# A change to a kernel

A Trainium2 kernel in raw Bass. Each change is traced through the code before it is run; then its result is given, and at the end why.

## The inputs

From the reference program:

~~~python
kernel_name = 'mk_metaformer_d2_conv_nchw384_r4_8709e0'
~~~

The reference program's inputs, by name, type and shape:

~~~text
x: float32 [4, 96, 56, 56]
L0_conv_w_v: float32 [96, 1, 3, 3]
L0_conv_b_v: float32 [96]
L0_conv_w_q: float32 [96, 1, 3, 3]
L0_conv_b_q: float32 [96]
L0_conv_w_k: float32 [96, 1, 3, 3]
L0_conv_b_k: float32 [96]
L0_conv_w_off1: float32 [96, 1, 3, 3]
L0_conv_b_off1: float32 [96]
L0_conv_ln_g: float32 [96]
L0_conv_ln_b: float32 [96]
L0_conv_w_off2: float32 [2, 96]
L0_conv_w_out: float32 [96, 96]
L0_ffn_gate_w: float32 [96, 4]
L0_ffn_gate_b: float32 [4]
L0_ffn_w1: float32 [4, 96, 384]
L0_ffn_b1: float32 [4, 384]
L0_ffn_w2: float32 [4, 384, 96]
L0_ffn_b2: float32 [4, 96]
L1_conv_w77: float32 [96, 1, 7, 7]
L1_conv_b77: float32 [96]
L1_conv_w53: float32 [96, 1, 5, 3]
L1_conv_b53: float32 [96]
L1_conv_w35: float32 [96, 1, 3, 5]
L1_conv_b35: float32 [96]
L1_conv_w7w: float32 [96, 1, 1, 7]
L1_conv_w7h: float32 [96, 1, 7, 1]
L1_conv_w5w: float32 [96, 1, 1, 5]
L1_conv_w5h: float32 [96, 1, 5, 1]
L1_ffn_gate_w: float32 [96, 4]
L1_ffn_gate_b: float32 [4]
L1_ffn_w1: float32 [4, 96, 384]
L1_ffn_b1: float32 [4, 384]
L1_ffn_w2: float32 [4, 384, 96]
L1_ffn_b2: float32 [4, 96]
~~~

## The kernel

This version passes the check below. Parts that the changes do not touch are left out, as marked.

~~~python
import math
from collections import namedtuple
from contextlib import ExitStack
import concourse.bass as bass
from concourse import mybir
F32 = mybir.dt.float32
F32R = mybir.dt.float32r
I32 = mybir.dt.int32
U32 = mybir.dt.uint32
ALU = mybir.AluOpType
ACT = mybir.ActivationFunctionType
AX_X = mybir.AxisListType.X
NB, C, SIDE = 4, 96, 56
PIX = SIDE * SIDE
KSIDE = SIDE // 2
POINTS = KSIDE * KSIDE
E, HID = 4, 384
SCALE = 32 ** -0.5
SUB = 2 * SIDE
NSUB = 4
TILE = NSUB * SUB
TILES = PIX // TILE
SUBS = TILES * NSUB
CHUNKS = E * HID // 128
CPE = HID // 128
G = 3
Q = 4
QPIX = PIX // Q
QROWS = SIDE // Q
QPTS = POINTS // Q
HPTS = QPTS // 2
GQ = 2 * Q
VBLK = QPIX // SUB
YCOL = QPIX // 2
PAD_A, PAD_C = 1, 3
ROWS_A = QROWS + 2 * PAD_A
CG = 6
CGROUPS = C // CG
# ... lines 39 to 41 left out
K_IN, K_OUT = CG * BAND, CG * QROWS
XCOLS = BANDS * SIDE
T_OWN, T_PIX, T_ATT = 4, 5, 7
FILLS = CGROUPS // 2
FILL_STEP, FILL_CHUNK, FILL_PITCH, FILL_MM = 4, 2, 7, 3
LN_C_EPS, LN_T_EPS, TOPK_EPS = 1e-6, 1e-5, 1e-9
LN_EPS = {"c": LN_C_EPS, "f": LN_T_EPS}
# ... lines 49 to 55 stand in the diff
NORM_SLOT = {0: ("a", 2), 1: ("c", 0), 2: ("a", 3), 3: ("c", 1), 4: ("c", 2), 5: ("c", 3)}
ATTN_SLOT = {2: 0, 3: 2}
CONV_SLOT = [1, 3, 4, 5]
LEAD = 15
START_JOBS = {0: [("a0", 0), ("a0", 1)], 1: [("a0", 2), ("a0", 3)], 2: [("a0", 4), ("a0", 5)],
# ... lines 61 to 68 stand in the diff
for _slot, _p in STEPS:
    if _slot < 0:
        _todo = [(what[0], int(what[1]), tile) for what, tile in START_JOBS.get(_p, [])]
    elif _p <= 2:
# ... lines 73 to 85 left out
for _i, _step in enumerate(STEPS):
    LATE[_step] = [job for job in JOBS[STEPS[_i - 1]] if job.place == 1] if _i > 0 else []
# ... lines 88 to 104 stand in the diff
        if 0 <= i < FILLS * FILL_PITCH:
            return b, i // FILL_PITCH, i % FILL_PITCH
    return None, None, None
def metaformer_kernel(nc, a, out):
    with ExitStack() as ctx:
# ... lines 110 to 113 left out
        def sem(name):
            return ctx.enter_context(nc.semaphore(name))
        def scratch(name, shape):
            return nc.dram_tensor(name, shape, F32, kind="Internal").ap()
        norm = {"a": scratch("norm_a", (NB, C, (SIDE + 2 * PAD_A) * SIDE)),
                "c": scratch("norm_c", (NB, SIDE + 2 * PAD_C, C, SIDE))}
        pad = {"a": PAD_A, "c": PAD_C}
        x_in = a["x"].rearrange("b c h w -> b c (h w)")
        x_attn = scratch("x_attn", (NB + 1, C, PIX))[1:NB + 1]
# ... lines 123 to 129 stand in the diff
        ln_src = {"a": x_in, "c": x_ffn0}
        ffn_src = [(x_attn, x_conv)[l][b] for l, b in FFN]
# ... lines 132 to 135 left out
        zeros = sb("zeros", [128, PAD_C * SIDE])
# ... lines 137 to 195 left out
        xq = x_mem[:, 0:G * ROWS_A * SIDE].rearrange("p (g n) -> p g n", g=G)
        xt = x_mem[0:K_IN, :].rearrange("p (r g x) -> p r g x", g=CGROUPS, r=BANDS)
        vq_mem = sb("vq_mem", [128, 2 * G * QPIX])
        value = vq_mem[:, 0:G * QPIX].rearrange("p (g n) -> p g n", g=G)
        query = vq_mem[:, G * QPIX:2 * G * QPIX].rearrange("p (g n) -> p g n", g=G)
        kon_mem = sb("kon_mem", [128, 2 * G * QPTS + 4 * 2 * G * 128])
        key = kon_mem[:, 0:G * QPTS].rearrange("p (g n) -> p g n", g=G)
        off = kon_mem[:, G * QPTS:2 * G * QPTS].rearrange("p (g n) -> p g n", g=G)
# ... lines 204 to 208 left out
        pixels = pix_mem[0:SUB, :]
        v_tok = pixels[:, 0:VBLK * Q * C].rearrange("p (q j c) -> p q j c", j=VBLK, q=Q)
# ... lines 211 to 225 left out
        m2 = sb("m2", [128, G, Q * C])
        rows_w = m2[0:32, :, :].rearrange("p g n -> p (g n)")[:, 0:CONV_W]
        res_mem = sb("res_mem", [128, CGROUPS * XCOLS])
        x_res = res_mem[0:C, 0:PIX]
# ... lines 230 to 237 left out
        h_ps = [bank(f"h_ps{i}") for i in range(H_BANKS)]
        y_ps = [bank(f"y_ps{i}") for i in range(Y_BANKS)]
        lt_ps, lb_ps, lg_ps, at_ps = bank("lt_ps"), bank("lb_ps"), bank("lg_ps"), bank("at_ps")
# ... lines 241 to 244 left out
        taps_spread = sem("taps_spread")
        taps_set = sem("taps_set")
        w1_split = sem("w1_split")
        pool_set = sem("pool_set")
        pads_done = {k: sem(f"pads_done_{k}") for k in "ac"}
        wexp_ps = sem("wexp_ps")
        w_out_spread = sem("w_out_spread")
        wexp_done = sem("wexp_done")
        wc_done = sem("wc_done")
# ... lines 254 to 270 left out
        norm_st = {(k, b, i): sem(f"norm_st_{k}{b}{i}") for k in "ac" for b in range(NB) for i in range(2)}
# ... lines 272 to 285 left out
        xq_ld = sem("xq_ld")
        a_step = sem("a_step")
        at_full = sem("at_full")
        at_free = sem("at_free")
# ... lines 290 to 295 left out
        values_st = sem("values_st")
# ... lines 297 to 299 left out
        attn_st = [sem(f"attn_st{q}") for q in range(Q)]
        acc_ld = [sem(f"acc_ld{i}") for i in range(PARTS)]
        xt_ld = sem("xt_ld")
        conv_st = [sem(f"conv_st{b}") for b in range(NB)]
# ... lines 304 to 310 stand in the diff
        at_order = [("attn", 0), ("attn", 1), ("attn", 2), ("gen", 0), ("conv", 0), ("attn", 3), ("gen", 1),
                    ("conv", 1), ("conv", 2), ("conv", 3)]
# ... lines 313 to 327 stand in the diff
                at = FILL_STEP * CHUNKS + FILL_CHUNK + FILL_PITCH * (FILLS // PARTS * (piece + 1) - 1) + 5
                ahead, p = divmod(at // CHUNKS, TILES)
                CONV_STORE[CONV_SLOT[b] + ahead, p] = b, piece
                ACC_LOAD[CONV_SLOT[b], 3 + piece] = b, piece
        def norm_stores(norm, parity, tiles=TILES):
            return 16 * sum(job.norm == norm and job.n % 2 == parity and job.tile < tiles for job in PLACED)
        def f_count(job):
            return TILES * job.image + job.tile
        def ring(tau):
# ... lines 337 to 342 stand in the diff
            sp.dma_start(ident[:, :], a["c_ident"]).then_inc(ident_ld, 16)
            sp.wait_ge(pool_set, 2)
            def zero_pads(k):
                n = pad[k] * SIDE
                for edge in range(2):
                    if k == "a":
                        dst = norm[k][:, :, edge * (n + PIX):edge * (n + PIX) + n].rearrange("b c n -> c b n")
                    else:
                        rows = slice(edge * (PAD_C + SIDE), edge * (PAD_C + SIDE) + PAD_C)
                        dst = norm[k][:, rows].rearrange("b y c x -> b (y c x)").rearrange("b (c n) -> c b n", c=C)
                    sp.dma_start(dst, zeros[0:C, 0:n].unsqueeze(1).broadcast_to([C, NB, n])).then_inc(pads_done[k], 16)
            def const(dst, src):
                sp.dma_start(dst, src).then_inc(const_ld, 16)
# ... lines 356 to 368 left out
            def load_norm(n):
# ... lines 370 to 377 left out
                else:
                    u = job.image
                    src = ffn_src[u]
# ... lines 381 to 386 left out
                sp.dma_start(ln_x[n % 2][:, :], src[:, tile_cols(job.tile)]).then_inc(ln_loaded[n % 2], 16)
            def store_norm(job):
                if job.kind == "c":
                    k, b = job.norm
                    at = job.tile * TILE + pad[k] * SIDE
                    sp.wait_ge(ln_moved, job.n + 1)
                    if k == "a":
                        dst, src = norm[k][b][:, at:at + TILE], ln_cm[job.n % 2][:, :]
                    else:
# ... lines 396 to 402 stand in the diff
                    sp.wait_ge(a_step, A_ALL * b)
# ... lines 404 to 413 stand in the diff
                    if b == 0:
                        sp.wait_ge(pads_done["c"], 16 * 2)
                    else:
                        sp.wait_ge(at_free, AT["conv", b - 1] + FILLS)
                for i in range(2):
                    sp.wait_ge(norm_st["c", b, i], norm_stores(("c", b), i, BAND_TILES[r]))
# ... lines 420 to 439 left out
            def load_acc(b, part):
                if part == 0:
                    sp.wait_ge(ffn_st[SLOT[0, b]], 16 * TILES)
                    if b % 2 == 0:
                        sp.wait_ge(at_free, AT["attn", b + b // 2] + AT_USES)
                    else:
                        for q in range(Q):
                            sp.wait_ge(attn_st[q], 16 * NB)
# ... lines 448 to 452 left out
            def store_conv(b, part):
                sp.wait_ge(at_free, AT["conv", b] + FILLS // PARTS * (part + 1))
# ... lines 455 to 457 left out
            def load_taps():
                sp.wait_ge(wc_done, 1)
                with nc.allow_non_contiguous_dma("small"):
                    sp.dma_start(wc_dram.rearrange("(g c) n -> c g n", g=G), w_c[0::Q]).then_inc(wc_st, 16)
                    sp.dma_start(bc_dram.rearrange("(g c) -> c g", g=G), b_c[0::Q, 0]).then_inc(wc_st, 16)
# ... lines 463 to 469 left out
                            .then_inc(toep_ld, 16)
# ... lines 471 to 484 stand in the diff
                sp.dma_start(x_attn[b][:, cols], x_res[:, cols]).then_inc(attn_st[q], 16)
            load_norm(0)
            load_norm(1)
# ... lines 488 to 541 stand in the diff
                if (slot, p) == (0, 5):
                    load_taps()
                if u is not None:
# ... lines 545 to 556 left out
        def _(act):
            act.sem_inc(gelu_done, H_BANKS)
            def load(dst, src):
                act.dma_start(dst, src).then_inc(taps_ld, 16)
# ... lines 561 to 601 left out
            def take_off(b, h):
                full(b, AT_OFF + h)
                act.copy(off_t[:, h, :], at_ps[0:HPTS, 0:G * 128]).then_inc(at_free, 1)
            def take_value(b, j):
                full(b, AT_VAL + j)
                act.copy(v_tok[:, :, j, :].rearrange("p q c -> p c q"),
                         at_ps[0:SUB, 0:G * 128].rearrange("p (c q) -> p c q", q=Q)).then_inc(at_free, 1)
            def take_key(b, h):
                full(b, AT_KEY + h)
                act.copy(key_t[:, h, :], at_ps[0:HPTS, 0:G * 128]).then_inc(at_free, 1)
            def take_kv(b):
# ... lines 613 to 618 left out
                ins.then_inc(at_free, 1)
            def take_m2(b, g):
                full(b, AT_M2 + g)
                act.copy(m2[:, g, :], at_ps[:, 0:Q * C]).then_inc(at_free, 1)
# ... lines 623 to 625 left out
            def tanh_pos(b):
                act.wait_ge(o_step, O_STEPS * b + 10)
                act.activation(o_pos[:, :, :], o_pos[:, :, :], ACT.Tanh).then_inc(o_tanh, 1)
# ... lines 629 to 631 left out
            def take_gates(u):
# ... lines 633 to 635 left out
                act.copy(g_tr[:, :], lg_ps[0:SE, 128:128 + SUB]).then_inc(g_moved, 1)
# ... lines 637 to 660 stand in the diff
                        act.wait_ge(h_full, CHUNKS * k + c + 1)
                        act.wait_ge(hid_used, CHUNKS * k + c + 1)
                        act.activation(hidden[c % HID_RING][:, :], h_ps[c % H_BANKS][:, 0:TILE], ACT.Gelu,
# ... lines 664 to 669 left out
                    for job in JOBS[slot, p]:
                        if slot < 0 and c == LEAD_APPLY[job.place] or slot >= 0 and c == APPLY and job.place == 0:
# ... lines 672 to 678 stand in the diff
                    if p == 0 and c == 3 and u is not None:
                        take_gates(u)
                if (slot, p) == (-1, 2):
                    act.wait_ge(taps_spread, 1)
                    act.copy(all_w[:, :], at_ps[:, 0:CONV_W]).then_inc(taps_set, 1)
        N_CONST, N_TAPS = const_count[0], taps_count[0]
        @block.gpsimd
        def _(pool):
            pool.memset(zeros[:, :], 0.0).then_inc(pool_set, 1)
# ... lines 688 to 692 left out
            def scale_rows(job):
# ... lines 694 to 697 left out
                pool.tensor_tensor(ln_rstd[n % 2][:, :], ln_ve[n % 2][:, :], minus_half[0:SUB, 0:NSUB], ALU.pow)\
                    .then_inc(ln_scale, 1)
            def scale_off(b):
                pool.wait_ge(o_var, b + 1)
# ... lines 702 to 736 stand in the diff
                    pe.matmul(at_ps[:, 0:C], w_out_q[:, g * 128:(g + 1) * 128], ident[0:C, 0:C],
                              start=True, stop=True).then_inc(wexp_ps, 1)
                pe.wait_ge(wexp_done, G)
            def turn_in(job):
# ... lines 741 to 744 left out
                for s in range(NSUB):
                    last = pe.transpose(lt_ps[0:SUB, s * C:(s + 1) * C], ln_x[n % 2][:, s * SUB:(s + 1) * SUB],
                                        ident[0:C, 0:C])
                last.then_inc(ln_turned, 1)
            def turn_back(job):
# ... lines 750 to 755 left out
                last.then_inc(ln_back, 1)
            def scores(job):
# ... lines 758 to 765 left out
                last.then_inc(scored, 1)
            def second(k, l, c):
                e, j = c // CPE, c % CPE
                pe.wait_ge(gelu_done, H_BANKS + CHUNKS * k + c + 1)
# ... lines 770 to 773 left out
            def first(k, l, c):
                pe.wait_ge(gelu_done, CHUNKS * k + c + 1)
# ... lines 776 to 780 left out
            def use(b, i):
                if AT["attn", b] + i > 0:
                    pe.wait_ge(at_free, AT["attn", b] + i)
            def turn(b, i, src, width):
                use(b, i)
                for g in range(G):
                    last = pe.transpose(at_ps[0:width, g * 128:(g + 1) * 128], src(g), ident[:, :])
                last.then_inc(at_full, 1)
            def turn_off(b, h):
                if h == 0:
# ... lines 791 to 796 stand in the diff
                    pe.wait_ge(a_step, A_ALL * b + A_TAPS)
                turn(b, AT_KEY + h, lambda g: key[:, g, h * HPTS:(h + 1) * HPTS], HPTS)
            def keys_values(b):
                pe.wait_ge(val_done, b + 1)
                use(b, AT_KV)
                for g in range(G):
                    for h in range(2):
                        last = pe.matmul(at_ps[:, g * 128:(g + 1) * 128], val_t[:, h, g * 128:(g + 1) * 128],
                                         key_t[:, h, g * 128:(g + 1) * 128], start=(h == 0), stop=(h == 1))
                last.then_inc(at_full, 1)
            def times_w_out(b, g):
                use(b, AT_M2 + g)
                pe.matmul(at_ps[:, 0:Q * C], kv[:, g, :], w_exp[:, g, :], start=True, stop=True)\
                    .then_inc(at_full, 1)
            def times_query(b, i):
# ... lines 812 to 829 stand in the diff
                        keys_values(b)
                    elif M2_CHUNK <= c < M2_CHUNK + G:
# ... lines 832 to 837 stand in the diff
                             ident[0:SUB, 0:SUB]).then_inc(g_turned, 1)
            def make_toeplitz(n, i):
                pe.wait_ge(at_free, AT["gen", n] + i)
# ... lines 841 to 844 left out
                for j, ro in enumerate(rows):
                    last = pe.matmul(at_ps[0:K_IN, j * CGROUPS * 7:(j + 1) * CGROUPS * 7],
                                     pick[:, CG * (QROWS - 1 - ro):CG * (QROWS - 1 - ro) + K_IN], taps_cd[:, :],
                                     start=True, stop=True)
                last.then_inc(at_full, 1)
            def conv_fill(b, f, i):
                if i == 0:
                    pe.wait_ge(at_free, AT["conv", b] + f)
                    if f == 0:
                        pe.wait_ge(xt_ld, 16 * BANDS * (b + 1))
                for n in range(FILL_MM * i, min(14, FILL_MM * (i + 1))):
# ... lines 856 to 858 left out
                    last = pe.matmul(ps[:, :, x0:x1], toep(g, dx), xt[:, :, g, x0 + dx - 3:x1 + dx - 3],
                                     start=(n % 7 == 0), stop=(n % 7 == 6))
                    if n == 13:
# ... lines 862 to 871 stand in the diff
                        first(TILES * u + p, FFN[u][0], c)
# ... lines 873 to 877 left out
                    for job in JOBS[slot, p]:
                        if c == TURN_IN[job.place]:
                            turn_in(job)
                        if c == (BACK if slot >= 0 else LEAD_BACK) and job.place == 0:
# ... lines 882 to 888 stand in the diff
                    if (slot, p) in GEN_STEP and c in (3, 5, 7, 9):
# ... lines 890 to 902 left out
        def _(dve):
# ... lines 904 to 984 left out
            def sum_residual(u, m):
# ... lines 986 to 992 left out
                dve.tensor_tensor(ffn_out[:, :], part[:, 0, :], res[:, :], ALU.add).then_inc(summed, 1)
            def taps3(out_ap, in_ap, n, g, base, at, step, stride):
                side = SIDE // stride
                rows_in = in_ap.rearrange("p (r x) -> p r x", x=SIDE)
                rows_out = out_ap.rearrange("p (r x) -> p r x", x=side)
                order = [(0, 1)] + [(dy, dx) for dy in range(3) for dx in range(3) if (dy, dx) != (0, 1)]
                done = []
                for i, (dy, dx) in enumerate(order):
                    x0 = 1 if dx == 0 else 0
                    x1 = side - 1 if dx == 2 and stride == 1 else side
                    c0 = stride * x0 + dx - 1
                    nr = QROWS // stride
                    src = rows_in[:, dy:dy + stride * (nr - 1) + 1:stride, c0:c0 + stride * (x1 - x0 - 1) + 1:stride]
                    dst = rows_out[:, :, x0:x1]
                    w = w_a[:, n, g, dy * 3 + dx:dy * 3 + dx + 1]
                    def op(i=i, src=src, dst=dst, w=w):
                        if i == 0:
                            ins = dve.tensor_scalar(dst, src, w, b_a[:, n, g:g + 1], ALU.mult, ALU.add)
                        else:
                            dve.wait_ge(a_step, base + at + step * (i - 1) + 1)
                            ins = dve.scalar_tensor_tensor(dst, src, w, dst, ALU.mult, ALU.add)
                        ins.then_inc(a_step, 1)
                    done.append(op)
                return done
# ... lines 1017 to 1033 stand in the diff
                for g0, groups, part_t in toep_parts[n:]:
                    src = at_ps[0:K_IN, 0:rows * CGROUPS * 7].rearrange("p (r t) -> p t r", r=rows)[
# ... lines 1036 to 1040 left out
                ins.then_inc(at_free, 1)
            def add_fill(b, f):
                dve.wait_ge(at_full, AT["conv", b] + f + 1)
# ... lines 1044 to 1048 left out
                ins.then_inc(at_free, 1)
# ... lines 1050 to 1057 left out
            def add_y(b, i):
                if i == 0:
# ... lines 1060 to 1066 stand in the diff
                link = chain(b, 0)
                v = off_t[:, :, :].rearrange("p h (c q) -> p h q c", q=Q)
# ... lines 1069 to 1075 left out
                dve.tensor_scalar(o_ve[:, :], o_mv[:, :, 1], LN_T_EPS, None, ALU.add).then_inc(o_var, 1)
            def apply_off(b):
# ... lines 1078 to 1102 left out
            def positions(b):
# ... lines 1104 to 1110 left out
                link(dve.tensor_scalar(o_fl[:, :, :], o_fl[:, :, :], 0.0, float(SIDE - 2), ALU.max, ALU.min))
                dve.tensor_tensor(o_w[:, :, :], o_pos[:, :, :], o_fl[:, :, :], ALU.subtract)
# ... lines 1113 to 1119 stand in the diff
                    ins = dve.tensor_tensor(o_cw[:, k, :], wy[:, 0, :], wx[:, 1, :], ALU.mult)
                link(ins)
            def sample_row(b, r):
                full = [HPTS, GQ, C]
                total = off_t[:, :, :].rearrange("p h n -> p (h n)").rearrange("p (g c) -> p g c", c=C)
                n = [VAL_STEPS * b + 3 * r]
                def corner(k):
                    return corner_pairs[:, r, :, k * C:(k + 1) * C]
                def weight(k):
                    return o_cw[:, 2 * r + k, :].unsqueeze(2).broadcast_to(full)
                def link(ins):
                    ins.then_inc(val_step, 1)
                    n[0] += 1
                    dve.wait_ge(val_step, n[0])
                dve.wait_ge(gathered[r], 16 * GQ * (b + 1))
                for k in range(2):
                    to = total if 2 * r + k == 0 else o_n[:, :, :]
                    link(dve.tensor_tensor(to, corner(k), weight(k), ALU.mult))
                    if 2 * r + k == 3:
                        vt = val_t[:, :, :].rearrange("p h (c q) -> p h q c", q=Q)
                        dve.tensor_tensor(vt, total.rearrange("p (h q) c -> p h q c", h=2),
                                          o_n[:, :, :].rearrange("p (h q) c -> p h q c", h=2), ALU.add)\
                            .then_inc(val_done, 1)
                    elif 2 * r + k > 0:
                        link(dve.tensor_tensor(total, total, o_n[:, :, :], ALU.add))
# ... lines 1145 to 1186 left out
            ORDER = ("normalize0", "combine0", "split_late", "combine1", "normalize1", "combine2", "split0", "scores",
                     "combine3", "gates", "sum", "sum_experts", "sum_residual", "end")
            READY = dict(normalize0=2.4, combine0=3.95, split_late=4.2, combine1=6.95, normalize1=7.8, combine2=9.95,
                         split0=10.0, scores=10.6, combine3=12.95, gates=13, sum=13, sum_experts=13, sum_residual=13,
# ... lines 1191 to 1200 stand in the diff
                        done = ((first - slot) * TILES + FILL_STEP - p) * CHUNKS + FILL_CHUNK + FILL_PITCH * f + 4.9
                        names = [m for m in ORDER if READY[m] >= done]
                        if 0 <= done < CHUNKS and names[0] == name:
# ... lines 1204 to 1217 stand in the diff
                    here |= {"combine0", "combine1", "combine2", "combine3", "sum", "sum_experts", "sum_residual"}
                if 0 in jobs:
# ... lines 1220 to 1245 stand in the diff
                    if name == "normalize0" and 0 in jobs:
                        normalize(jobs[0])
                    if name == "normalize1" and 1 in jobs:
# ... lines 1249 to 1286 left out
    for name, value in {**inputs, **_constants()}.items():
# ... lines 1288 to 1294 left out
~~~

## The check

Each version is built for the chip and then run in the instruction-level simulator with its race detector on. The run must end, and the outputs must be finite and agree with the reference within bounds. A version can fail by a data race, a semaphore race, a deadlock, NaN or inf, wrong values, a read of memory that it has not written, or a refusal by the build. The simulator fills memory that was never written with NaN and refuses most reads of bytes that still belong to an earlier tile.

## Change 1, to the kernel above

~~~diff
--- before.py
+++ after.py
@@ -49,7 +49,6 @@
 PARTS = 4
 HID_RING, H_BANKS, Y_BANKS = 4, 2, 2
 XRING = 8
-QUARTER_TILES = 4
 FFN = [(0, 0), (0, 1), (0, 2), (1, 0), (0, 3), (1, 1), (1, 2), (1, 3)]
 SLOTS = len(FFN)
 SLOT = {image: u for u, image in enumerate(FFN)}
@@ -61,8 +60,8 @@
               3: [("a0", 6), ("a1", 0)], 4: [("a1", 1), ("a1", 2)], 5: [("a1", 3), ("a1", 4)],
               6: [("a1", 5), ("a1", 6)], 11: [("f0", 0), ("f0", 1)], 12: [("f0", 2), ("f0", 3)],
               13: [("f0", 4), ("f0", 5)], 14: [("f0", 6), ("a2", 0)]}
-START_ATTN = {4: (0, 0), 5: (0, 1), 6: (0, 2), 7: (0, 3), 8: (0, 4), 9: (0, 5), 10: (0, 6),
-              11: (1, 0), 12: (1, 1), 13: (1, 2), 14: (1, 3)}
+START_ATTN = {4: [(0, 0)], 5: [(0, 1)], 6: [(0, 2)], 7: [(0, 3)], 8: [(0, 4)], 9: [(1, 0), (0, 5)], 10: [(1, 1), (0, 6)],
+              11: [(1, 2)], 12: [(1, 3)]}
 STEPS = [(-1, p) for p in range(LEAD)] + [(slot, p) for slot in range(SLOTS) for p in range(TILES)]
 Job = namedtuple("Job", "n place kind image tile norm step")
 JOBS, PLACED = {}, []
@@ -88,17 +87,17 @@
 GATE_STEP = {(-1, LEAD - 1): 0, **{(slot, TILES - 1): slot + 1 for slot in range(SLOTS - 1)}}
 def ffn_slot(slot):
     return slot if slot >= 0 else None
-def attn_stage(slot, p):
+def attn_stages(slot, p):
     if slot < 0:
-        return START_ATTN.get(p, (None, None))
+        return START_ATTN.get(p, [])
     if slot == 0 and p < 3:
-        return 1, p + 4
+        return [(1, p + 4)]
     for b, first in ATTN_SLOT.items():
         if slot == first and p >= 3:
-            return b, p - 3
+            return [(b, p - 3)]
         if slot == first + 1 and p < 3:
-            return b, p + 4
-    return None, None
+            return [(b, p + 4)]
+    return []
 def conv_chunk(slot, p, c):
     for b, first in enumerate(CONV_SLOT):
         i = ((slot - first) * TILES + p - FILL_STEP) * CHUNKS + c - FILL_CHUNK
@@ -123,7 +122,7 @@
         x_ffn0 = scratch("x_ffn0", (NB + 1, C, PIX))[1:NB + 1]
         x_conv = scratch("x_conv", (NB + 1, C, PIX))[1:NB + 1]
         x_out = out.rearrange("b c h w -> b c (h w)")
-        value_pairs = [scratch(f"value_pairs{b}", (PIX, 2, C)) for b in range(NB)]
+        value_pairs = [scratch(f"value_pairs{b}", (PIX + 1, 2, C)) for b in range(NB)]
         wc_dram = scratch("wc_dram", (C, 49))
         bc_dram = scratch("bc_dram", (C,))
         gates_dram = scratch("gates_dram", (SLOTS + 1, E * PIX))[1:SLOTS + 1]
@@ -304,7 +303,7 @@
         A_TAPS, Q_TAPS = G * 27, G * 9
         A_ALL = A_TAPS + Q_TAPS
         AT_USES = 2 + VBLK + 2 + 1 + G + 2 * Q
-        AT_OFF, AT_VAL, AT_KEY, AT_KV, AT_M2, AT_Y = 0, 2, 2 + VBLK, 4 + VBLK, 5 + VBLK, 5 + VBLK + G
+        AT_VAL, AT_OFF, AT_KEY, AT_KV, AT_M2, AT_Y = 0, VBLK, 2 + VBLK, 4 + VBLK, 5 + VBLK, 5 + VBLK + G
         GEN_RO = 4
         GEN = -(-QROWS // GEN_RO)
         GEN_STEP = {(1, 3): 0, (3, 3): 1}
@@ -313,15 +312,17 @@
         at_size = {"attn": AT_USES, "gen": GEN, "conv": FILLS}
         AT = {user: sum(at_size[kind] for kind, _ in at_order[:i]) for i, user in enumerate(at_order)}
         O_STEPS, G_STEPS, VAL_STEPS = 19, 12, 6
-        A_FIRST = G * 18
+        A_VAL, A_FIRST = G * 9, G * 18
         TURNS, KEY_TURNS = 2, 5
-        KV_CHUNK, M2_CHUNK, Y_CHUNK = 0, 1, 4
+        KV_CHUNK, M2_CHUNK, Y_CHUNK = 1, 2, 5
+        Q_ROUNDS = {3: (0, 3), 4: (3, 9)}, {4: (0, 5), 5: (5, 8), 6: (8, 9)}
         TURN_IN = 1, 6
         APPLY, BACK, MOVE, SCORES = 6, 7, 8, 9
         LATE_APPLY, LATE_BACK, LATE_MOVE, LATE_SCORES = 1, 2, 3, 5
         LEAD_APPLY, LEAD_BACK, LEAD_MOVE, LEAD_SCORES, LEAD_LATE_MOVE = (3, 8), 8, 9, 10, 4
         const_count, taps_count = [0], [0]
         BAND_TILES = [3, 4, 6, 7]
+        QUARTER_TILES = [2, 4, 6, 7]
         CONV_STORE, ACC_LOAD = {}, {}
         for b in range(NB):
             for piece in range(PARTS):
@@ -337,6 +338,8 @@
             return slice(tau % XRING * TILE, tau % XRING * TILE + TILE)
         def tile_cols(m):
             return slice(m * TILE, (m + 1) * TILE)
+        def y_bank(b, i):
+            return h_ps[i % 2] if b == 0 else at_ps
         block = ctx.enter_context(nc.Block())
         @block.sync
         def _(sp):
@@ -396,7 +399,7 @@
                         dst = norm[k][b][at // SIDE:(at + TILE) // SIDE].rearrange("y c x -> c y x")
                         src = ln_cm[job.n % 2][:, :].rearrange("c (y x) -> c y x", x=SIDE)
                     sp.dma_start(dst, src).then_inc(norm_st[k, b, job.n % 2], 16)
-            def load_quarters(b):
+            def load_quarter(b, q):
                 if b == 0:
                     sp.wait_ge(pads_done["a"], 16 * 2)
                 else:
@@ -404,10 +407,9 @@
                 if b == 3:
                     sp.wait_ge(at_free, AT["conv", 0] + FILLS)
                 for i in range(2):
-                    sp.wait_ge(norm_st["a", b, i], norm_stores(("a", b), i))
-                src = norm["a"][b].rearrange("(g c) n -> c g n", g=G)
-                for q in range(Q):
-                    sp.dma_start(xq[q::Q], src[:, :, q * QPIX:q * QPIX + ROWS_A * SIDE]).then_inc(xq_ld, 16)
+                    sp.wait_ge(norm_st["a", b, i], norm_stores(("a", b), i, QUARTER_TILES[q]))
+                sp.dma_start(xq[q::Q], norm["a"][b].rearrange("(g c) n -> c g n", g=G)[
+                    :, :, q * QPIX:q * QPIX + ROWS_A * SIDE]).then_inc(xq_ld, 16)
             def load_band(b, r):
                 if r == 0:
                     sp.wait_ge(a_step, A_ALL * (3 if b == 0 else NB))
@@ -471,14 +473,11 @@
                     sp.wait_ge(pool_set, 5)
                     at = CG * (QROWS - 1)
                     sp.dma_start(pick[:, at:at + CG * 7], a["c_ident"][0:CG * 7, 0:CG * 7]).then_inc(pick_ld, 16)
-            def store_values(b):
-                sp.wait_ge(at_free, AT["attn", b] + AT_VAL + VBLK)
-                v = pixels[:, 0:Q * VBLK * C].rearrange("p (s c) -> p s c", c=C)
-                for dst, src in ((value_pairs[b][:, 0].rearrange("(s p) c -> p s c", p=SUB), v),
-                                 (value_pairs[b][SUB - 1:PIX - 1, 1].rearrange("(s p) c -> p s c", p=SUB),
-                                  v[:, 1:]),
-                                 (value_pairs[b][0:SUB - 1, 1], v[1:SUB, 0])):
-                    sp.dma_start(dst, src).then_inc(values_st, 16)
+            def store_values(b, j):
+                sp.wait_ge(at_free, AT["attn", b] + AT_VAL + j + 1)
+                for side in range(2):
+                    sp.dma_start(value_pairs[b][1 - side:PIX + 1 - side, side].rearrange(
+                        "(q j p) c -> j p q c", q=Q, p=SUB)[j], v_tok[:, :, j, :]).then_inc(values_st, 16)
             def store_attn(b, q):
                 sp.wait_ge(at_free, AT["attn", b] + AT_Y + 2 * (q + 1))
                 cols = slice(q * QPIX, (q + 1) * QPIX)
@@ -488,54 +487,62 @@
             zero_pads("a")
             for (slot, p), after in zip(STEPS, STEPS[1:] + [None]):
                 u = ffn_slot(slot)
-                b, stage = attn_stage(slot, p)
+                stages = {stage: b for b, stage in attn_stages(slot, p)}
                 jobs = {job.place: job for job in JOBS[slot, p]}
                 coming = {job.place: job for job in JOBS.get(after, [])}
                 conv = CONV_SLOT.index(slot) if slot in CONV_SLOT else None
-                if stage == 6:
-                    store_attn(b, 0)
+                if 6 in stages:
+                    store_attn(stages[6], 0)
                 if 0 in coming:
                     load_norm(coming[0].n)
-                if stage == 0 and b == 0:
-                    load_quarters(b)
+                if slot < 0 and p in (2, 3):
+                    load_quarter(0, p - 2)
+                if 0 in stages:
+                    for q in range(2 if slot < 0 and p == 4 else 0, Q if slot < 0 else 3):
+                        load_quarter(stages[0], q)
                 for job in LATE[slot, p]:
                     store_norm(job)
+                if 0 in stages and slot >= 0:
+                    load_quarter(stages[0], 3)
                 if u is not None and p == 0:
                     sp.wait_ge(gates_st[u], 16)
                     load_gates(u, 0, 0)
                     load_gates(u, 0, 1)
                     load_res(u, 0)
-                if stage == 0 and b > 0:
-                    load_quarters(b)
                 if p == 2 and conv is not None:
                     load_band(conv, 0)
                     load_band(conv, 1)
                 if p == 3 and conv is not None:
                     load_band(conv, 3)
-                if stage == 4:
+                if 4 in stages:
+                    b = stages[4]
                     for q in range(Q):
                         if b > 0:
                             sp.wait_ge(attn_st[q], 16 * b)
                     sp.dma_start(x_res[:, :], x_in[b]).then_inc(xres_ld, 16)
                 if u is not None and p < TILES - 1:
                     load_gates(u, p + 1, 0)
-                if stage == 6:
-                    store_attn(b, 1)
+                if 6 in stages:
+                    store_attn(stages[6], 1)
                 if slot < 0 and 1 in coming:
                     load_norm(coming[1].n)
+                if 2 in stages:
+                    for j in range(3):
+                        store_values(stages[2], j)
                 if 0 in jobs:
                     store_norm(jobs[0])
                 if p == 2 and conv is not None:
                     load_band(conv, 2)
-                if stage == 6:
-                    store_attn(b, 2)
+                if 6 in stages:
+                    store_attn(stages[6], 2)
                 if slot >= 0 and 1 in coming:
                     load_norm(coming[1].n)
-                if stage == 2:
-                    store_values(b)
-                if stage == 6:
-                    store_attn(b, 3)
-                if (slot, p) == (-1, 2):
+                if 2 in stages:
+                    for j in range(3, VBLK):
+                        store_values(stages[2], j)
+                if 6 in stages:
+                    store_attn(stages[6], 3)
+                if (slot, p) == (-1, 4):
                     load_constants()
                 if (slot, p) == (-1, 7):
                     zero_pads("c")
@@ -637,24 +644,23 @@
                 act.wait_ge(g_moved, u + 1)
                 act.dma_start(gates_dram[u].rearrange("(s t) -> s t", t=SUB), g_tr[:, :]).then_inc(gates_st[u], 16)
             def attention(b, stage, c):
-                if stage == 2 and c >= TURNS:
-                    if c < TURNS + 2:
-                        take_off(b, c - TURNS)
-                    elif c < TURNS + 2 + VBLK:
-                        take_value(b, c - TURNS - 2)
-                if stage == 3 and c == 1:
+                if stage == 2 and TURNS <= c < TURNS + VBLK:
+                    take_value(b, c - TURNS)
+                if stage == 2 and TURNS + VBLK <= c < TURNS + VBLK + 2:
+                    take_off(b, c - TURNS - VBLK)
+                if stage == 3 and c == 7:
                     gelu_off(b)
-                if stage == 3 and c in (KEY_TURNS, KEY_TURNS + 1):
+                if stage == 4 and c == 0:
+                    tanh_pos(b)
+                if stage == 4 and c in (KEY_TURNS, KEY_TURNS + 1):
                     take_key(b, c - KEY_TURNS)
-                if stage == 3 and c == 8:
-                    tanh_pos(b)
                 if stage == 6 and c == KV_CHUNK:
                     take_kv(b)
                 if stage == 6 and M2_CHUNK <= c < M2_CHUNK + G:
                     take_m2(b, c - M2_CHUNK)
             for slot, p in STEPS:
                 u = ffn_slot(slot)
-                b, stage = attn_stage(slot, p)
+                stages = attn_stages(slot, p)
                 for c in range(CHUNKS):
                     if u is not None:
                         k, l = TILES * u + p, FFN[u][0]
@@ -672,7 +678,7 @@
                             apply(job)
                         if c == (MOVE if slot >= 0 else LEAD_MOVE) and job.place == 0:
                             move(job)
-                    if b is not None:
+                    for b, stage in stages:
                         attention(b, stage, c)
                     if (slot, p) in GATE_STEP and c == 10:
                         exp_scores(GATE_STEP[slot, p])
@@ -702,35 +708,36 @@
                 pool.tensor_tensor(o_rstd[:, :], o_ve[:, :], minus_half[0:HPTS, :], ALU.pow).then_inc(o_scale, 1)
             def gather(b, first, last):
                 pool.wait_ge(o_index, b + 1)
-                pool.wait_ge(values_st, 48 * (b + 1))
+                pool.wait_ge(values_st, 16 * 2 * VBLK * (b + 1))
                 for i in range(first, last):
                     r, g = i // GQ, i % GQ
                     pool.indirect_dma_start(
                         corner_pairs[:, r, g, :], None,
-                        value_pairs[b][0:PIX - 1].rearrange("n i c -> n (i c)"),
+                        value_pairs[b].rearrange("n i c -> n (i c)"),
                         bass.IndirectOffsetOnAxis(ap=o_idx[:, r, g:g + 1], axis=0)).then_inc(gathered[r], 16)
             for slot, p in STEPS:
-                b, stage = attn_stage(slot, p)
+                stages = attn_stages(slot, p)
                 jobs = {job.place: job for job in JOBS[slot, p]}
                 if 0 in jobs:
                     scale_rows(jobs[0])
-                if stage == 2:
-                    scale_off(b)
-                if stage == 4:
-                    gather(b, 0, 5)
-                if stage == 5:
-                    gather(b, 10, 2 * GQ)
+                stages = {stage: b for b, stage in stages}
+                if 3 in stages:
+                    scale_off(stages[3])
+                if 4 in stages:
+                    gather(stages[4], 0, 5)
+                if 5 in stages:
+                    gather(stages[5], 10, 2 * GQ)
                 if 1 in jobs:
                     scale_rows(jobs[1])
-                if stage == 4:
-                    gather(b, 5, 10)
+                if 4 in stages:
+                    gather(stages[4], 5, 10)
         @block.tensor
         def _(pe):
             pe.sem_inc(hid_used, HID_RING)
             pe.wait_ge(ident_ld, 16)
             def spread_w_out():
                 pe.wait_ge(w_out_spread, 1)
-                pe.wait_ge(taps_set, 1)
+                pe.wait_ge(at_free, AT["attn", 0] + AT_KEY)
                 for g in range(G):
                     if g > 0:
                         pe.wait_ge(wexp_done, g)
@@ -791,6 +798,8 @@
                     pe.wait_ge(a_step, A_ALL * b + A_FIRST)
                 turn(b, AT_OFF + h, lambda g: off[:, g, h * HPTS:(h + 1) * HPTS], HPTS)
             def turn_value(b, j):
+                if j == 0:
+                    pe.wait_ge(a_step, A_ALL * b + A_VAL)
                 turn(b, AT_VAL + j, lambda g: value[:, g, j * SUB:(j + 1) * SUB], SUB)
             def turn_key(b, h):
                 if h == 0:
@@ -812,18 +821,17 @@
                 if i == 0:
                     pe.wait_ge(a_step, A_ALL * (b + 1))
                 q, h = i // 2, i % 2
-                use(b, AT_Y + i)
+                use(b, AT_Y + max(0, i - (b == 0)))
                 for g in range(G):
-                    last = pe.matmul(at_ps[0:C, 0:YCOL], m2[:, g, q * C:(q + 1) * C],
+                    last = pe.matmul(y_bank(b, i)[0:C, 0:YCOL], m2[:, g, q * C:(q + 1) * C],
                                      query[:, g, h * YCOL:(h + 1) * YCOL], start=(g == 0), stop=(g == G - 1))
                 last.then_inc(at_full, 1)
             def attention(b, stage, c):
-                if stage == 2 and c >= TURNS:
-                    if c < TURNS + 2:
-                        turn_off(b, c - TURNS)
-                    elif c < TURNS + 2 + VBLK:
-                        turn_value(b, c - TURNS - 2)
-                if stage == 3 and c in (KEY_TURNS, KEY_TURNS + 1):
+                if stage == 2 and TURNS <= c < TURNS + VBLK:
+                    turn_value(b, c - TURNS)
+                if stage == 2 and TURNS + VBLK <= c < TURNS + VBLK + 2:
+                    turn_off(b, c - TURNS - VBLK)
+                if stage == 4 and c in (KEY_TURNS, KEY_TURNS + 1):
                     turn_key(b, c - KEY_TURNS)
                 if stage == 6:
                     if c == KV_CHUNK:
@@ -832,6 +840,8 @@
                         times_w_out(b, c - M2_CHUNK)
                     elif Y_CHUNK <= c < Y_CHUNK + 2 * Q:
                         times_query(b, c - Y_CHUNK)
+                        if c == CHUNKS - 1:
+                            times_query(b, 2 * Q - 1)
             def turn_gates(u):
                 pe.wait_ge(g_step, G_STEPS * (u + 1))
                 pe.transpose(lg_ps[0:SE, 128:128 + SUB], g_s[:, :, :].rearrange("p e s -> p (e s)"),
@@ -862,10 +872,10 @@
                         last.then_inc(at_full, 1)
             for slot, p in STEPS:
                 u = ffn_slot(slot)
-                b, stage = attn_stage(slot, p)
+                stages = attn_stages(slot, p)
                 if u is not None:
                     pe.wait_ge(split, TILES * u + p + 1)
-                if (slot, p) == (-1, 4):
+                if (slot, p) == (-1, 8):
                     spread_w_out()
                 for c in range(CHUNKS):
                     if u is not None:
@@ -882,7 +892,7 @@
                             turn_back(job)
                         if c == (SCORES if slot >= 0 else LEAD_SCORES) and job.place == 0 and job.kind == "f":
                             scores(job)
-                    if b is not None:
+                    for b, stage in stages:
                         attention(b, stage, c)
                     if p == 0 and c == 2 and u is not None:
                         turn_gates(u)
@@ -1017,17 +1027,22 @@
             def attn_taps(b, stage):
                 base = A_ALL * b
                 srcs = [xq[:, g, 0:ROWS_A * SIDE] for g in range(G)]
-                if stage == 0:
-                    lists = [taps3(value[:, g, :], srcs[g], 0, g, base, g, 2, 1) for g in range(2)]
-                elif stage == 1:
-                    lists = [taps3(value[:, 2, :], srcs[2], 0, 2, base, 18, 4, 1)]
-                    lists += [taps3(off[:, g, :], srcs[g], 2, g, base, 19 + g, 4, 2) for g in range(G)]
-                elif stage == 2:
+                q0, q1 = Q_ROUNDS[b > 0].get(stage, (0, 0))
+                lists, more = [], []
+                if stage < 2:
+                    lists = [taps3(value[:, g, :], srcs[g], 0, g, base, g, 2, 1)[0 if stage == 0 else 6:6 if stage == 0 else 9]
+                             for g in range(2)]
+                if stage == 1:
+                    more = taps3(value[:, 2, :], srcs[2], 0, 2, base, 18, 1, 1)
+                if stage == 2:
+                    lists = [taps3(off[:, g, :], srcs[g], 2, g, base, A_VAL + g, 3, 2) for g in range(G)]
+                if stage == 3:
                     lists = [taps3(key[:, g, :], srcs[g], 1, g, base, A_FIRST + g, 3, 2) for g in range(G)]
-                else:
-                    lists = [taps3(query[:, g, :], srcs[g], 3, g, base, A_TAPS + g, 3, 1)[3 * (stage - 3):3 * (stage - 2)]
-                             for g in range(G)]
-                return [op for some in zip(*lists) for op in some]
+                    more = [op for some in zip(*[taps3(query[:, g, :], srcs[g], 3, g, base, A_TAPS + g, 3, 1)[q0:q1]
+                                                 for g in range(G)]) for op in some]
+                if stage > 3:
+                    lists = [taps3(query[:, g, :], srcs[g], 3, g, base, A_TAPS + g, 3, 1)[q0:q1] for g in range(G)]
+                return [op for some in zip(*lists) for op in some] + more
             def spread_taps(n, i):
                 dve.wait_ge(at_full, AT["gen", n] + i + 1)
                 rows = min(QROWS - i * GEN_RO, GEN_RO)
@@ -1060,7 +1075,7 @@
                     dve.wait_ge(xres_ld, 16 * (b + 1))
                 dve.wait_ge(at_full, AT["attn", b] + AT_Y + i + 1)
                 cols = slice(i * YCOL, (i + 1) * YCOL)
-                dve.tensor_tensor(x_res[:, cols], at_ps[0:C, 0:YCOL], x_res[:, cols], ALU.add).then_inc(at_free, 1)
+                dve.tensor_tensor(x_res[:, cols], y_bank(b, i)[0:C, 0:YCOL], x_res[:, cols], ALU.add).then_inc(at_free, 1)
             def norm_off(b):
                 base = AT["attn", b]
                 dve.wait_ge(at_free, base + AT_OFF + 2)
@@ -1113,7 +1128,7 @@
                 link(dve.scalar_tensor_tensor(o_idf[:, :], o_fl[:, 0, :], float(SIDE), o_fl[:, 1, :],
                                               ALU.mult, ALU.add))
                 link(dve.tensor_scalar(o_u[:, :, :], o_w[:, :, :], -1.0, 1.0, ALU.mult, ALU.add))
-                for k, d in enumerate((0, SIDE)):
+                for k, d in enumerate((1, SIDE + 1)):
                     ins = dve.tensor_scalar(o_idx[:, k, :], o_idf[:, :], float(d), None, ALU.add)
                 ins.then_inc(o_index, 1)
                 for k, (wy, wx) in enumerate(((o_u, o_u), (o_u, o_w), (o_w, o_u), (o_w, o_w))):
@@ -1191,10 +1206,10 @@
                          end=14)
             TAPS_BEFORE = dict(normalize0=3, combine0=3, split_late=0, combine1=9, normalize1=6, combine2=1, split0=0,
                                scores=1, combine3=8, gates=0, sum=1, sum_experts=0, sum_residual=0, end=4)
-            BESIDE = {(2, "combine1"): norm_off, (2, "combine2"): apply_off, (3, "combine0"): offsets,
-                      (3, "combine2"): positions}
-            Y_BEFORE = {"combine0": 0, "split_late": 0, "combine1": 2, "normalize1": 4, "combine2": 5, "combine3": 7,
-                        "end": 8}
+            TAPS_FIRST = dict(TAPS_BEFORE, normalize0=0, combine0=0, combine1=0, normalize1=4, combine2=6, combine3=8)
+            BESIDE = {(2, "combine3"): norm_off, (3, "combine0"): apply_off, (3, "normalize1"): offsets,
+                      (4, "normalize0"): positions}
+            Y_BEFORE = {"combine1": (0,), "normalize1": (1, 2), "combine2": (3, 4), "combine3": (5, 6), "end": (7,)}
             def fills_before(slot, p, name):
                 for f in range(FILLS):
                     for b, first in enumerate(CONV_SLOT):
@@ -1204,14 +1219,16 @@
                             add_fill(b, f)
             for slot, p in STEPS:
                 u = ffn_slot(slot)
-                b, stage = attn_stage(slot, p)
+                stages = attn_stages(slot, p)
                 jobs = {job.place: job for job in JOBS[slot, p]}
                 late = [job for job in LATE[slot, p] if job.kind == "f"]
-                ops = attn_taps(b, stage) if b is not None and stage < 6 else []
+                by_stage = {stage: b for b, stage in stages}
+                ops = [op for b, stage in stages for op in attn_taps(b, stage)]
                 if (slot, p) == (-1, 4):
                     dve.wait_ge(taps_set, 1)
+                if (slot, p) == (-1, 8):
                     prepare_weights()
-                if ops and stage == 0 and b == 3:
+                if by_stage.get(0) == 3:
                     dve.wait_ge(conv_st[0], 16 * CG * PARTS)
                 here = {"end"}
                 if u is not None:
@@ -1220,26 +1237,26 @@
                     here.add("normalize0")
                 if 1 in jobs:
                     here.add("normalize1")
-                share = [TAPS_BEFORE[name] if name in here else 0 for name in ORDER]
+                before = TAPS_FIRST if 0 in by_stage and slot >= 0 else TAPS_BEFORE
+                share = [before[name] if name in here else 0 for name in ORDER]
                 at = 0
                 for i, name in enumerate(ORDER):
                     till = len(ops) * sum(share[:i + 1]) // sum(share)
-                    if at == 0 and till > 0 and stage == 0:
-                        dve.wait_ge(xq_ld, 16 * Q * (b + 1))
+                    if at == 0 and till > 0 and 0 in by_stage:
+                        dve.wait_ge(xq_ld, 16 * Q * (by_stage[0] + 1))
                     for op in ops[at:till]:
                         op()
                     at = till
-                    if (stage, name) in BESIDE:
-                        BESIDE[stage, name](b)
-                    if stage == 5 and name == "combine0":
-                        sample_row(b, 0)
-                    if stage == 5 and name == "combine3":
-                        sample_row(b, 1)
-                    if stage == 6 and name in Y_BEFORE:
-                        for y in range(Y_BEFORE[name] - 2 if name != "combine2" and name != "end" else
-                                       Y_BEFORE[name] - 1, Y_BEFORE[name]):
-                            if y >= 0:
-                                add_y(b, y)
+                    for b, stage in stages:
+                        if (stage, name) in BESIDE:
+                            BESIDE[stage, name](b)
+                        if stage == 5 and name == "combine1":
+                            sample_row(b, 0)
+                        if stage == 5 and name == "combine3":
+                            sample_row(b, 1)
+                    if 6 in by_stage:
+                        for y in Y_BEFORE.get(name, ()):
+                            add_y(by_stage[6], y)
                     fills_before(slot, p, name)
                     if (slot, p) in GEN_STEP and name in ("split_late", "combine1", "normalize1", "combine2"):
                         spread_taps(GEN_STEP[slot, p], ("split_late", "combine1", "normalize1", "combine2").index(name))
~~~

### Trace

1. The hunks in order.
 - Constants: `QUARTER_TILES` becomes a list. `START_ATTN` holds lists, so (-1,9) and (-1,10) carry two images.
 - `attn_stages` returns a list of pairs. `value_pairs` gains a row.
 - AT numbering: values 0..6, offs 7..8, keys 9..10. `A_VAL`=27 and `Q_ROUNDS` are new. KV, M2 and Y chunks move by one. `y_bank` sends image 0's y to `h_ps`.
 - SP: quarters are loaded singly, values are stored per block `j`, constants load at (-1,4).
 - ACT: values are taken before offs, keys in stage 4, gelu at stage 3 c 7, tanh at stage 4 c 0.
 - Pool: new `values_st` count, `scale_off` in stage 3, full-table gather.
 - PE: `spread_w_out` moves to (-1,8) and waits on `at_free`. `turn_value` gets a wait. Turns are reordered, keys are turned in stage 4, y uses `y_bank`.
 - DVE: `attn_taps` is redistributed, `add_y` uses `y_bank`, indices gain 1, `prepare_weights` moves to (-1,8). `BESIDE`, `Y_BEFORE` and `TAPS_FIRST` change, and stage 6 may now have taps.

2. Quarter loads. Do the tile counts cover the rows? A tile is 448/56 = 8 rows, and quarter q reads image rows 14q-1 to 14q+14. q=0 ends at row 14 (tile 1), q=1 at 28 (tile 3), q=2 at 42 (tile 5), and q=3 needs all tiles. `[2, 4, 6, 7]` is right.
 In the lead, q=0 is issued at p=2. Tile 0 is stored at p=0 and tile 1 late at p=1. Tile 5 is place 1 at p=2 and is stored late at p=3, before q=2 at p=4. Tile 6 is stored at p=3. No SP wait here precedes its own store. Whether two stores of one parity can be in flight depends on the mover's wait for `ln_cm`, whose lines are left out.

3. Value table. Side 0 fills rows 1..3136 with v[n-1], and side 1 fills rows 0..3135 with v[n]. Index x+1 therefore reads v[x], v[x+1]. The largest index is 54*56+54+57 = 3135, which is written on both sides. The two unwritten halves (row 0 side 0, row 3136 side 1) are never gathered. Seven blocks of two DMAs give 224 per image, the value of `16 * 2 * VBLK * (b + 1)`.

4. `a_step` numbering. Stage 0 issues 2*6 = 12 ops and stage 1 issues 2*3 + 9, so the count is 27 = `A_VAL`. Op (i,g) of the first pair has number 2i+g+1, and its wait `base + at + step * (i - 1) + 1` names its predecessor. Value 2 starts at 18 with step 1. Off adds 27, giving 54 = `A_FIRST`. Key adds 27, giving 81 = `A_TAPS`. Query adds 27, giving 108 = `A_ALL`. The rounds 3+6 and 5+3+1 both make 9. The numbering agrees.

5. `at_ps` and `h_ps`. Is the first turn ordered after ACT's copy into `all_w`? `turn_value(0, 0)` waits for `a_step` 27, and DVE waits for `taps_set` at (-1,4) before any tap. `spread_w_out` waits for `at_free` 9, meaning all values and offs are taken, and keys are turned only after `wexp_done` reaches G.
 In `h_ps`, y 2 waits for `AT_Y + 1`, which is y 0 added. PE's `use(1, 0)` at (-1,11) waits for all 23 uses of image 0, before `first` writes these banks in slot 0.

6. Stage 2 on DVE. All 27 off taps now belong to stage 2, and `(2, "combine3"): norm_off` stands in the same step. Are all taps issued before `norm_off` waits? At (-1,6) the stages are [(0,2)] and the jobs are ("a1",5) and ("a1",6). `u` is None, so `here` is {end, normalize0, normalize1}.
 `TAPS_BEFORE` gives shares 3, 6 and 4, a sum of 13.
 - normalize0: 27*3//13 = 6.
 - normalize1: 27*9//13 = 18.
 - combine2 to combine3: still 18.
 - end: 27.
 So when the loop reaches "combine3", the `a_step` increments issued are 27+18 = 45.

7. What `norm_off(0)` waits for: `dve.wait_ge(at_free, base + AT_OFF + 2)` = 9. The eighth and ninth increments come from ACT's `take_off`, after `full(b, AT_OFF + h)`. PE's `turn_off(0, 0)`, at c = 9, first executes `pe.wait_ge(a_step, A_ALL * b + A_FIRST)` = 54.
 The nine missing taps are issued only at "end", later in DVE's own program. Could another increment lift `at_free`? Values give 7. Image 0's keys and y, the gen pieces and the fills come after offs in PE's order. Nothing else lifts `a_step`, which only `taps3` increments. DVE waits for ACT, ACT for PE, and PE for DVE.

8. Did the earlier form avoid this? Off taps were in stage 1 and `norm_off` in stage 2, so 54 was reached a step earlier. The new placement removed that distance. In an FFN slot the shares sum to 36, and combine3 ends at 27*32//36 = 24, again short of 27. The order of events does not depend on timing.

9. Stage 6 for b > 0 holds a second instance. Three taps (round 8) are left, and `add_y(b, 0)` stands at "combine1". Image 1 is at (0,2). With both normalizes present, combine1 has issued 3*15//36 = 1, and the last tap comes at "end". `times_query` with i = 0 waits for `A_ALL * (b + 1)` = 216, while 214 are issued. `add_y` waits for `at_full` from that matmul. This would also stick, but later. Image 0 has no stage 6 taps.

10. Remaining places. Value b=1 is overwritten at (-1,9), after DVE's wait for `at_free` 9. Query b=1 is written in slot 0, after `add_y` of image 0. The y chunks 5..11 with the extra call at c = 11 cover 0..7. `positions` at stage 4 normalize0 needs tanh, whose input comes from stage 3. None of these gives an earlier fault.

11. Weighing. The circle at (-1,6) is certain on every schedule and is met first, since DVE's queue is in order and the needed taps stand behind the wait. The stage 6 circle would come later. The forecast is that DVE, ACT and PE stop in the lead-in, before any FFN slot begins.

Verdict before the run: it deadlocks (chance of passing: 3 in 100).

### Result

The version deadlocked.

~~~text
DeadlockException: Deadlock detected!
simulate(): machine quiescent with 20 timeline(s) still parked — deadlock:
  core 0 I-12606: parked on SemWait { wait: SyncWait { sync_type: semaphore, id: 179, ant_name: Some("at_free"), wait_mode: sem_ge_imm, wait_value: Some(9), wait_reg: None }, receive_overhead_ns: 7 }
  core 0 I-160: parked on SemWait { wait: SyncWait { sync_type: semaphore, id: 128, ant_name: Some("ln_moved"), wait_mode: sem_ge_imm, wait_value: Some(14), wait_reg: None }, receive_overhead_ns: 0 }
  core 0 I-1629: parked on SemWait { wait: SyncWait { sync_type: semaphore, id: 178, ant_name: Some("at_full"), wait_mode: sem_ge_imm, wait_value: Some(8), wait_reg: None }, receive_overhead_ns: 8 }
[cut]
~~~

## Trying a fix

Steps 6 and 7: the wait for `at_free` 9 is `norm_off(0)`; `at_full` 8 is the first off turn, and `ln_moved` 14 follows. Later stage 2 steps also need all taps before `norm_off` at "combine3". Shares must close before each dependent wait, step 9's included, hence the share tables.

~~~diff
--- before.py
+++ after.py
@@ -1208,4 +1208,6 @@
                                scores=1, combine3=8, gates=0, sum=1, sum_experts=0, sum_residual=0, end=4)
             TAPS_FIRST = dict(TAPS_BEFORE, normalize0=0, combine0=0, combine1=0, normalize1=4, combine2=6, combine3=8)
+            TAPS_OFF = dict(TAPS_BEFORE, scores=0, combine3=0, sum=0, end=0)
+            TAPS_Y = dict(TAPS_OFF, normalize1=0, combine2=0)
             BESIDE = {(2, "combine3"): norm_off, (3, "combine0"): apply_off, (3, "normalize1"): offsets,
                       (4, "normalize0"): positions}
@@ -1239,4 +1241,8 @@
                     here.add("normalize1")
                 before = TAPS_FIRST if 0 in by_stage and slot >= 0 else TAPS_BEFORE
+                if 2 in by_stage:
+                    before = TAPS_OFF
+                if 6 in by_stage and slot >= 0:
+                    before = TAPS_Y
                 share = [before[name] if name in here else 0 for name in ORDER]
                 at = 0
~~~

At (-1,6) the shares 3 and 6 issue all 27 off taps by "normalize1", so `a_step` reaches 54 before `norm_off`. In FFN slots they end by "combine2", and the last three query taps by "combine1". At (-1,10) the old table stays, since only "end" is present there. No share sum becomes zero. The remaining risk is a fault hidden so far, such as a race in the moved buffers or a wait in a left-out line. Chance of passing: 69 in 100.

The patched version passed the check.

The pass confirms that the tables in `TAPS_OFF` and `TAPS_Y` together remove every deadlock; neither ran alone, and the patched version was not run on a chip. The patch cures the fault, keeps the change's layout, and gives up only the later spread of these taps. In the lead, `norm_off` at "end" would also open this circle by the printed order, though it was not run. That `ln_moved` 14 "follows" rests partly on left-out lines. In each slot the loop issues `ops[at:till]` before it calls `BESIDE`, so taps shared to "combine3" still stand before `norm_off` in DVE's own program.

## Why change 1 failed

The rule comes from the code: an in-order engine cannot wait for something that depends on its own later instructions. In the passing kernel the off taps were in stage 1 and `norm_off` in stage 2, so the step between them protected the wait.

A chip would hang as well, since no timing breaks the circle; the Trainium skill page on debugging hangs lists unsatisfiable waits as a cause.

The trace in hindsight. The trace's forecast was right, and steps 6 and 7 decided it.

Step 8 is false in "the shares sum to 36" and "27*32//36 = 24". "scores" is never added to `here`, so the sum is 35, "combine3" ends at 30, and 27*30//35 = 23, still short.

Step 9 repeats the 36, but 3*15//35 is also 1, so 214 against 216 holds. No run shows that second circle alone. The patched version removes it with `TAPS_Y`, which ends the three query taps by "combine1".

Step 10's tanh order and the mover doubt in step 2 rest partly on left-out lines. The pass is consistent with step 3, where the unwritten table halves are never gathered.

To carry over. When work is spread over slots of an in-order engine by integer shares, compute how much is issued before each slot that waits on another engine's use of that work, including the steps where few slots are present. Do this whenever a producer is moved into the same step as its waiter.
